# A change to a kernel

A Trainium2 kernel in raw Bass. Each change is traced through the code before it is run; then its result is given, and at the end why.

## The reference

~~~python
import numpy as np
import jax
import jax.numpy as jnp
def _softmax(x, axis=-1):
    return jax.nn.softmax(x, axis=axis)
def _gelu(x):
    return jax.nn.gelu(x, approximate=True)
def _silu(x):
    return jax.nn.silu(x)
def _sigmoid(x):
    return jax.nn.sigmoid(x)
def _layernorm(x, axis=-1, eps=1e-05):
    m = jnp.mean(x, axis=axis, keepdims=True)
    v = jnp.var(x, axis=axis, keepdims=True)
    return (x - m) / jnp.sqrt(v + eps)
def _scatter_add(tgt, idx, src, axis=0):
    return tgt.at[idx].add(src)
def _segment_sum(src, seg, n):
    return jax.ops.segment_sum(src, seg, n)
kernel_name = 'mk_cond_resid_d1_seqx_r4_9cdeb0'
def setup_inputs(seed: int=0):
    np.random.seed(seed)
    _w = jnp.asarray
    def _rec_inputs():
        import jax
        import jax.numpy as jnp
        _rk = jax.random.key(seed)
        x = -0.0003929 + 0.9999 * jax.random.normal(jax.random.fold_in(_rk, 1), (64, 64, 256), jnp.float32)
        _lenS = 64 - jax.random.randint(jax.random.fold_in(_rk, 7), (64,), 0, max(1, 64 // 4) + 1, jnp.int32)
        _lenS2 = 64 - jax.random.randint(jax.random.fold_in(_rk, 8), (64,), 0, max(1, 64 // 4) + 1, jnp.int32)
        itok_B_0_63 = jax.random.randint(jax.random.fold_in(_rk, 11), (64,), 0, 64, jnp.int32)
        return (x, itok_B_0_63)
    x, itok_B_0_63 = _rec_inputs()
    def _L0_cond_setup():
        import jax, jax.numpy as jnp
        import numpy as np
        NUM_CATEGORIES = 64
        INPUT_DIM = 256
        HIDDEN_DIM = 256
        B = 64
        S = 64
        key = jax.random.key(seed)
        kx, kc, kw = jax.random.split(key, 3)
        x = jax.random.normal(kx, (B, S, INPUT_DIM), dtype=jnp.float32)
        cat_ids = jax.random.randint(kc, (B,), 0, NUM_CATEGORIES, dtype=jnp.int32)
        W = 0.02 * jax.random.normal(kw, (NUM_CATEGORIES, INPUT_DIM, HIDDEN_DIM), dtype=jnp.float32)
        b = jnp.zeros((NUM_CATEGORIES, HIDDEN_DIM), dtype=jnp.float32)
        return {'x': x, 'cat_ids': cat_ids, 'W': W, 'b': b}
    _L0_cond_all = _L0_cond_setup()
    _L0_cond_in = {k: v for k, v in _L0_cond_all.items() if k in ('W', 'b')}
    del _L0_cond_all
    return {'x': x, 'itok_B_0_63': itok_B_0_63, 'L0_cond_W': _L0_cond_in['W'], 'L0_cond_b': _L0_cond_in['b']}
def reference(x, itok_B_0_63, L0_cond_W, L0_cond_b):
    import jax
    import jax.numpy as jnp
    def _L0_cond_ref(x, cat_ids, W, b):
        import jax, jax.numpy as jnp
        import numpy as np
        NUM_CATEGORIES = 64
        INPUT_DIM = 256
        HIDDEN_DIM = 256
        B = 64
        S = 64
        selected_W = W[cat_ids]
        selected_b = b[cat_ids]
        out = jnp.einsum('bsd,bdh->bsh', x, selected_W) + selected_b[:, None, :]
        return out
    x = x + _L0_cond_ref(x, itok_B_0_63, L0_cond_W, L0_cond_b)
    return x
_drawn_inputs = setup_inputs
def setup_inputs(seed=0):
    import zlib
    import numpy as np
    out = dict(_drawn_inputs(seed))
    spreads = {'L0_cond_b': (0.0, 0.1)}
    factors = {}
    for name, (base, spread) in spreads.items():
        noise = np.random.default_rng([zlib.crc32(name.encode()), seed]).standard_normal(out[name].shape)
        drawn = base * np.exp(spread * noise) if base else spread * noise
        out[name] = jnp.asarray(drawn.astype(out[name].dtype))
    for name, factor in factors.items():
        out[name] = (out[name] * factor).astype(out[name].dtype)
    return out
~~~

## The kernel

This version passes the check below.

~~~python
import concourse.bass as bass
from concourse import mybir
from contextlib import ExitStack
def conditional_residual(nc, x, cat_ids, w, bias, out):
    f32, bf16, i32 = mybir.dt.float32, mybir.dt.bfloat16, mybir.dt.int32
    ALU = mybir.AluOpType
    ACT = mybir.ActivationFunctionType
    P = 128
    B, S, D = x.shape
    C, _, H = w.shape
    E = D // P
    J = 2
    G = P * J // S
    M = P // G
    GROUPS = B // G
    PAIRS = GROUPS // 2
    XT_RING = 2
    IDLE = 18
    IDLE_AGAIN = 7
    COPIERS = ((0, (0,)), (1, (0, 1)), (0, (1,)))
    LANDED = GROUPS // 2
    OUT_BANKS = 6
    IN_FLIGHT = 16
    DIRECT = 2 * G
    OWN = DIRECT // G
    PARTS = 3
    BAND = 32
    TILES = P // 32
    HALVES = BAND // G // TILES
    BANDS = B // BAND
    MATRIX = E * H
    ABSENT = C * D * H
    TOP = 189
    NOTHING = B
    UNREAD = B + 1
    UNREADS = 4
    x_dram = x.rearrange("(g b) (s j) d -> (b s) g (j d)", b=G, j=J)
    out_dram = out.rearrange("(g b) (s j) d -> (b s) g (j d)", b=G, j=J)
    with ExitStack() as ctx:
        def sb(name, shape, dt):
            return ctx.enter_context(nc.sbuf_tensor(name, shape, dt))
        def ps(name, shape, dt):
            return ctx.enter_context(nc.psum_tensor(name, shape, dt))
        def sem(name):
            return ctx.enter_context(nc.semaphore(name))
        w_sb = sb("w_sb", [P, (UNREAD + 2 * UNREADS) * MATRIX], f32)
        x_sb = sb("x_sb", [P, GROUPS, J, D], f32)
        xt_sb = sb("xt_sb", [P, XT_RING, 2, J, E, P], f32)
        ids_row = sb("ids_row", [1, DIRECT], i32)
        ids_all = sb("ids_all", [C, B], i32)
        ids_diagonal = sb("ids_diagonal", [B, B], f32)
        ids_col = sb("ids_col", [B, 1], f32)
        ahead = sb("ahead", [B, GROUPS, G], f32)
        may_serve = sb("may_serve", [B, B], f32)
        same = sb("same", [B, B], bf16)
        exponent = sb("exponent", [B, 1], i32)
        weight = sb("weight", [B, 1], i32)
        counters = sb("counters", [B, 33], bf16)
        base_row = sb("base_row", [1, B], f32)
        source_row = sb("source_row", [1, B], i32)
        ones = sb("ones", [B, 33], bf16)
        served = sb("served", [33, B], f32)
        first_exponent = sb("first_exponent", [33, B], i32)
        own_slot = sb("own_slot", [33, B], f32)
        to_unread = sb("to_unread", [33, B], f32)
        aside = sb("aside", [33, B], f32)
        copy_row = sb("copy_row", [33, 2, B // 2, 2], i32)
        category = sb("category", [C, 1], f32)
        off_diagonal = sb("off_diagonal", [P, P], f32)
        ident = sb("ident", [P, P], f32)
        idle = sb("idle", [P, H], bf16)
        table = sb("table", [C, H], f32)
        has_category = sb("has_category", [C, BANDS, TILES, PARTS + 1, HALVES, G], f32)
        rest = sb("rest", [P, BANDS, H], f32)
        head = sb("head", [P, BANDS, H], bf16)
        bias_parts = sb("bias_parts", [P, BANDS, H], bf16)
        row = sb("row", [P, 1], i32)
        row_in_tile = sb("row_in_tile", [P, 1], i32)
        row_in_part = sb("row_in_part", [P, 1], i32)
        without_head = sb("without_head", [P, 1], f32)
        without_both = sb("without_both", [P, 1], f32)
        batch_row = sb("batch_row", [P, HALVES * G], i32)
        batch_here = sb("batch_here", [P, HALVES * G], bf16)
        own_rows = sb("own_rows", [P, HALVES * G, M], bf16)
        xt_ps = ps("xt_ps", [P, 2, J, E, P], f32)
        out_ps = [ps(f"out_ps{n}", [P, J, H], f32) for n in range(OUT_BANKS)]
        count_ps = out_ps[3]
        served_ps = out_ps[2]
        gather_ps = [out_ps[4 + n][:, 0, :] for n in range(BANDS)]
        ids_row_loaded = sem("ids_row_loaded")
        ids_loaded = sem("ids_loaded")
        ids_col_made = sem("ids_col_made")
        table_loaded = sem("table_loaded")
        ahead_made = sem("ahead_made")
        exponent_made = sem("exponent_made")
        off_diagonal_made = sem("off_diagonal_made")
        category_made = sem("category_made")
        row_made = sem("row_made")
        row_step = sem("row_step")
        batch_row_made = sem("batch_row_made")
        has_category_cleared = sem("has_category_cleared")
        shares_made = sem("shares_made")
        counters_step = sem("counters_step")
        may_serve_made = sem("may_serve_made")
        ident_made = sem("ident_made")
        base_made = sem("base_made")
        same_made = sem("same_made")
        counted = sem("counted")
        source_made = sem("source_made")
        ones_made = sem("ones_made")
        idle_made = sem("idle_made")
        nothing_made = sem("nothing_made")
        slot_numbers_made = sem("slot_numbers_made")
        slots_step = sem("slots_step")
        slots_made = sem("slots_made")
        own_rows_made = sem("own_rows_made")
        has_category_made = sem("has_category_made")
        bias_gathered = sem("bias_gathered")
        split_step = sem("split_step")
        bias_split = sem("bias_split")
        x_head_loaded = [sem(f"x_head_loaded{g}") for g in range(4)]
        x_loaded = [sem(f"x_loaded{m}") for m in range(PAIRS)]
        w_loaded = [sem(f"w_loaded{n}") for n in range(B)]
        w_copied = [sem("w_copied_by_act"), sem("w_copied_by_dve"), sem("w_copied_by_pool")]
        transposed = sem("transposed")
        xt_ready = sem("xt_ready")
        multiplied = sem("multiplied")
        added = sem("added")
        stored = sem("stored")
        block = ctx.enter_context(nc.Block())
        def values(eng, row, top):
            return nc.values_load_multi_w_load_instructions(
                row, engines=[eng.engine], min_val=0, max_val=top,
                skip_runtime_bounds_check_because="made on the chip from category numbers, which are below C")[1]
        def slot(at):
            return w_sb[:, bass.ds(at, MATRIX)]
        def load_x_head(eng, g):
            eng.dma_start(x_sb[:, g].rearrange("p j d -> p (j d)"), x_dram[:, g]).then_inc(x_head_loaded[g], 16)
        def load_x(eng, m):
            eng.dma_start(x_sb[:, 2 * m:2 * m + 2].rearrange("p g j d -> p g (j d)"),
                          x_dram[:, 2 * m:2 * m + 2]).then_inc(x_loaded[m], 16)
        def rows_ps(g, j):
            bank = g if g < GROUPS - 1 else g + j
            return out_ps[bank % OUT_BANKS][:, j]
        def matrix(n):
            return w_sb[:, n * MATRIX:(n + 1) * MATRIX]
        def place_weights(eng, copy, mine, g):
            if g == OWN:
                eng.wait_ge(slots_made, 2)
                eng.wait_ge(nothing_made, 1)
            for n in range(0 if g == OWN else (g - 1) * G, g * G):
                eng.wait_ge(w_loaded[n], 16)
            by_half, at = COPIERS[mine]
            slots = values(eng, copy_row[32:33, by_half, 2 * g + at[0]:2 * g + at[-1] + 1].rearrange("o i k -> o (i k)"),
                           (UNREAD + 2 * UNREADS - 1) * MATRIX)
            for i in range(len(at)):
                copied = len(at) * (g - OWN) + i
                reused = UNREADS * len(at) // 2
                if copied >= reused:
                    eng.wait_ge(w_copied[mine], copied - reused + 1)
                copy(slot(slots[2 * i + 1]), slot(slots[2 * i])).then_inc(w_copied[mine], 1)
        @block.sync
        def _(sp):
            sp.dma_start(ids_row[:, :], cat_ids[0:DIRECT].rearrange("(o b) -> o b", o=1)).then_inc(ids_row_loaded, 16)
            sp.dma_start(ids_all[:, :], cat_ids.rearrange("(o b) -> o b", o=1).to_broadcast([C, B])).then_inc(ids_loaded, 16)
            def load_matrix(n, at, **how):
                if n >= IN_FLIGHT:
                    sp.wait_ge(w_loaded[n - IN_FLIGHT], 16)
                sp.dma_start(w_sb[:, n * MATRIX:(n + 1) * MATRIX], bass.AP(w.tensor, at, [[MATRIX, P], [1, MATRIX]]), **how).then_inc(w_loaded[n], 16)
            sp.wait_ge(ids_row_loaded, 16)
            for g in range(OWN):
                ids = values(sp, ids_row[0:1, g * G:(g + 1) * G], C - 1)
                for b in range(G):
                    load_matrix(g * G + b, ids[b] * (D * H))
                if g == 0:
                    load_x_head(sp, 3)
            sp.wait_ge(source_made, 1)
            for start, end in ((DIRECT, 16), (16, 32), (32, 48), (48, 64)):
                sources = values(sp, source_row[0:1, start:end], C * ABSENT)
                for n in range(start, end):
                    load_matrix(n, sources[n - start], bounds_check="skip_entire_dma")
                    m, at = divmod(n, 2 * G)
                    if at == G - 1 and m + 1 < PAIRS:
                        load_x(sp, m + 1)
            for m in range(PAIRS - 2):
                sp.wait_ge(added, 2 * m + 2)
                sp.dma_start(out_dram[:, 2 * m:2 * m + 2], x_sb[:, 2 * m:2 * m + 2].rearrange("p g j d -> p g (j d)")).then_inc(stored, 16)
            for g in range(GROUPS - 4, GROUPS - 1):
                sp.wait_ge(added, g + 1)
                sp.dma_start(out_dram[:, g], x_sb[:, g].rearrange("p j d -> p (j d)")).then_inc(stored, 16)
            for j in range(J):
                sp.wait_ge(added, GROUPS + j)
                sp.dma_start(out_dram[:, GROUPS - 1, j * D:(j + 1) * D], x_sb[:, GROUPS - 1, j]).then_inc(stored, 16)
            sp.wait_ge(stored, 16 * (PAIRS - 2 + 3 + J))
        @block.scalar
        def _(act):
            for g in range(3):
                load_x_head(act, g)
            act.dma_start(table[:, :], bias).then_inc(table_loaded, 16)
            def copy(dst, src):
                return nc.scalar.activation(dst, src, ACT.Copy)
            def copy_transposes(m):
                act.wait_ge(transposed, 2 * m + 2)
                if m >= XT_RING:
                    act.wait_ge(multiplied, 2 * (m - XT_RING) + 2)
                copy(xt_sb[:, m % XT_RING].rearrange("p g j e s -> p (g j e s)"), xt_ps[:].rearrange("p g j e s -> p (g j e s)")).then_inc(xt_ready, 1)
            copy_transposes(0)
            placed = OWN
            for m in range(PAIRS - 1):
                copy_transposes(m + 1)
                until = 2 * m + (4 if m == 0 else 5)
                for g in range(placed, min(until, GROUPS)):
                    place_weights(act, copy, 0, g)
                placed = until
        @block.gpsimd
        def _(pool):
            def count(out, columns, step, multiplier, base=0):
                return nc.gpsimd.iota(out, pattern=[[step, columns]], base=base, channel_multiplier=multiplier,
                                      allow_small_or_imprecise_dtypes=True)
            nc.gpsimd.iota(ahead[:], pattern=[[G, GROUPS], [0, G]], base=0, channel_multiplier=-1,
                           allow_small_or_imprecise_dtypes=True).then_inc(ahead_made, 1)
            count(exponent[:], 1, 0, -2, TOP).then_inc(exponent_made, 1)
            count(off_diagonal[:], P, -1, 1).then_inc(off_diagonal_made, 1)
            count(category[:], 1, 0, 1).then_inc(category_made, 1)
            count(row[:], 1, 0, 1).then_inc(row_made, 1)
            count(batch_row[:], HALVES * G, 1, 0).then_inc(batch_row_made, 1)
            nc.gpsimd.memset(has_category[:], 0.0).then_inc(has_category_cleared, 1)
            nc.gpsimd.iota(own_slot[:], pattern=[[MATRIX, B]], base=0, channel_multiplier=0,
                           allow_small_or_imprecise_dtypes=True).then_inc(slot_numbers_made, 1)
            nc.gpsimd.iota(to_unread[:], pattern=[[-2 * UNREADS * MATRIX, B // UNREADS // 2], [0, 2 * UNREADS]],
                           base=UNREAD * MATRIX, channel_multiplier=0, allow_small_or_imprecise_dtypes=True).then_inc(slot_numbers_made, 1)
            nc.gpsimd.memset(w_sb[:, NOTHING * MATRIX:(NOTHING + 1) * MATRIX], 0.0).then_inc(nothing_made, 1)
            for g in range(OWN, GROUPS):
                place_weights(pool, nc.gpsimd.tensor_copy, 2, g)
        @block.vector
        def _(dve):
            nc.vector.memset(idle[:], 0.0).then_inc(idle_made, 1)
            nc.vector.memset(counters[:], 0.0).then_inc(counters_step, 1)
            nc.vector.memset(ones[:], 1.0).then_inc(ones_made, 1)
            dve.wait_ge(exponent_made, 1)
            nc.vector.tensor_scalar(weight[:], exponent[:], 23, None, ALU.logical_shift_left).then_inc(counters_step, 1)
            dve.wait_ge(counters_step, 2)
            nc.vector.memset(counters[:, 0:1], 1.0).then_inc(counters_step, 1)
            nc.vector.tensor_copy(counters[:, 32:33], weight[:].bitcast(f32)).then_inc(counters_step, 1)
            dve.wait_ge(off_diagonal_made, 1)
            nc.vector.tensor_scalar(ident[:], off_diagonal[:], 0.0, None, ALU.is_equal).then_inc(ident_made, 1)
            dve.wait_ge(ahead_made, 1)
            nc.vector.tensor_scalar(may_serve[:], ahead[:].rearrange("p g b -> p (g b)"), 1.0, None, ALU.is_ge).then_inc(may_serve_made, 1)
            dve.wait_ge(row_made, 1)
            nc.vector.tensor_scalar(row_in_tile[:], row[:], P // TILES - 1, None, ALU.bitwise_and).then_inc(row_step, 1)
            nc.vector.tensor_scalar(row_in_part[:], row[:], HALVES * G - 1, None, ALU.bitwise_and).then_inc(row_step, 1)
            dve.wait_ge(batch_row_made, 1)
            dve.wait_ge(row_step, 2)
            nc.vector.tensor_scalar(without_head[:], row_in_tile[:], float(HALVES * G), -1.0, ALU.is_ge, ALU.mult).then_inc(shares_made, 1)
            nc.vector.tensor_scalar(without_both[:], row_in_tile[:], float(2 * HALVES * G), -1.0, ALU.is_ge, ALU.mult).then_inc(shares_made, 1)
            nc.vector.tensor_tensor(batch_here[:], batch_row[:], row_in_part[:].to_broadcast([P, HALVES * G]), ALU.is_equal).then_inc(row_step, 1)
            dve.wait_ge(row_step, 3)
            nc.vector.tensor_copy(own_rows[:], batch_here[:].unsqueeze(2).to_broadcast([P, HALVES * G, M])).then_inc(own_rows_made, 1)
            dve.wait_ge(may_serve_made, 1)
            dve.wait_ge(ids_loaded, 16)
            dve.wait_ge(ident_made, 1)
            nc.vector.tensor_tensor_reduce(out=ids_diagonal[:], in0=ids_all[0:B, :], in1=ident[0:B, 0:B], scale=1.0, scalar=0.0,
                                           op0=ALU.mult, op1=ALU.add, accum_out=ids_col[:]).then_inc(ids_col_made, 1)
            dve.wait_ge(ids_col_made, 1)
            nc.vector.scalar_tensor_tensor(out=same[:], in0=ids_all[0:B, :], scalar=ids_col[:, 0:1], in1=may_serve[:],
                                           op0=ALU.is_equal, op1=ALU.mult).then_inc(same_made, 1)
            nc.vector.tensor_scalar(base_row[:], ids_all[0:1, :], float(D * H), None, ALU.mult).then_inc(base_made, 1)
            dve.wait_ge(base_made, 1)
            dve.wait_ge(counted, 1)
            nc.vector.scalar_tensor_tensor(out=source_row[:], in0=count_ps[0:1, 0, 0:B], scalar=float(ABSENT), in1=base_row[:],
                                           op0=ALU.mult, op1=ALU.add).then_inc(source_made, 1)
            dve.wait_ge(category_made, 1)
            dve.wait_ge(has_category_cleared, 1)
            for n in range(BANDS):
                ids = ids_all[:, n * BAND:(n + 1) * BAND].rearrange("c (half tile b) -> c tile half b", half=HALVES, tile=TILES)
                for part in range(PARTS):
                    nc.vector.tensor_scalar(has_category[:, n, :, part], ids, category[:, 0:1], None, ALU.is_equal).then_inc(has_category_made, 1)
            nc.vector.tensor_scalar(served[32:33, :], count_ps[32:33, 0, 0:B], 2.0 ** (TOP - 127 - 2 * NOTHING), None,
                                    ALU.add).then_inc(slots_step, 1)
            dve.wait_ge(slot_numbers_made, 2)
            dve.wait_ge(counted, 2)
            nc.vector.scalar_tensor_tensor(out=aside[32:33, :], in0=served_ps[32:33, 0, 0:B], scalar=0.0, in1=to_unread[32:33, :],
                                           op0=ALU.is_equal, op1=ALU.mult).then_inc(slots_step, 1)
            dve.wait_ge(slots_step, 2)
            nc.vector.tensor_scalar(first_exponent[32:33, :], served[32:33, :].bitcast(i32), 23, None,
                                    ALU.logical_shift_right).then_inc(slots_step, 1)
            nc.vector.tensor_tensor(copy_row[32:33, :, :, 1], aside[32:33, :].rearrange("o (i half) -> o half i", half=2),
                                    own_slot[32:33, :].rearrange("o (i half) -> o half i", half=2), ALU.add).then_inc(slots_made, 1)
            dve.wait_ge(slots_step, 3)
            nc.vector.tensor_scalar(copy_row[32:33, :, :, 0], first_exponent[32:33, :].rearrange("o (i half) -> o half i", half=2),
                                    -float(MATRIX // 2), float(TOP * MATRIX // 2), ALU.mult, ALU.add).then_inc(slots_made, 1)
            def split_bias(n):
                step = 3 * n
                dve.wait_ge(bias_gathered, n + 1)
                nc.vector.tensor_copy(head[:, n], gather_ps[n]).then_inc(split_step, 1)
                dve.wait_ge(shares_made, 2)
                dve.wait_ge(split_step, step + 1)
                nc.vector.scalar_tensor_tensor(out=rest[:, n], in0=head[:, n], scalar=without_head[:, 0:1], in1=gather_ps[n],
                                               op0=ALU.mult, op1=ALU.add).then_inc(split_step, 1)
                dve.wait_ge(split_step, step + 2)
                nc.vector.tensor_copy(head[:, n], rest[:, n]).then_inc(split_step, 1)
                dve.wait_ge(split_step, step + 3)
                nc.vector.scalar_tensor_tensor(out=bias_parts[:, n], in0=head[:, n], scalar=without_both[:, 0:1], in1=rest[:, n],
                                               op0=ALU.mult, op1=ALU.add).then_inc(bias_split, 1)
            def add_x(g):
                if g < GROUPS - 1:
                    dve.wait_ge(multiplied, g + 1)
                    nc.vector.tensor_tensor(x_sb[:, g], out_ps[g % OUT_BANKS][:], x_sb[:, g], ALU.add).then_inc(added, 1)
                else:
                    for j in range(J):
                        dve.wait_ge(multiplied, GROUPS + j)
                        nc.vector.tensor_tensor(x_sb[:, g, j], rows_ps(g, j), x_sb[:, g, j], ALU.add).then_inc(added, 1)
            for n in range(BANDS):
                split_bias(n)
            placed = OWN
            for g in range(GROUPS):
                add_x(g)
                until = g + (3 if g < LANDED else 4)
                for to_place in range(placed, min(until, GROUPS)):
                    place_weights(dve, nc.vector.tensor_copy, 1, to_place)
                placed = until
        @block.tensor
        def _(pe):
            def transpose_pair(m):
                if m > 0:
                    pe.wait_ge(xt_ready, m)
                for half in range(2):
                    if m < 2:
                        pe.wait_ge(x_head_loaded[2 * m + half], 16)
                    else:
                        pe.wait_ge(x_loaded[m], 16)
                    for j in range(J):
                        for e in range(E):
                            made = nc.tensor.transpose(xt_ps[:, half, j, e, :], x_sb[:, 2 * m + half, j, e::E], ident[:])
                    made.then_inc(transposed, 1)
            def own_bias(g, first=True):
                band, half, tile = g * G // BAND, g // TILES % HALVES, g % TILES
                rows = slice(tile * P // TILES, (tile + 1) * P // TILES)
                if g >= OUT_BANKS:
                    pe.wait_ge(added, g - OUT_BANKS + 1)
                if g == GROUPS - 1:
                    last_bias(0)
                    return None
                return nc.tensor.matmul(out_ps[g % OUT_BANKS][:], own_rows[rows, half * G:(half + 1) * G, :],
                                        bias_parts[rows, band, :].unsqueeze(1).to_broadcast([P // TILES, J, H]),
                                        start=first, stop=not first, skip_group_check=True)
            def last_bias(j):
                band, half, tile = BANDS - 1, HALVES - 1, TILES - 1
                rows = slice(tile * P // TILES, P)
                pe.wait_ge(added, GROUPS - OUT_BANKS + j)
                nc.tensor.matmul(rows_ps(GROUPS - 1, j), own_rows[rows, half * G:(half + 1) * G, :], bias_parts[rows, band, :],
                                 start=True, stop=False, skip_group_check=True)
            def products(g, bias_first=True):
                pe.wait_ge(xt_ready, g // 2 + 1)
                for b in range(G):
                    pe.wait_ge(w_loaded[g * G + b], 16)
                if g >= OWN:
                    for copied, (_, at) in zip(w_copied, COPIERS):
                        pe.wait_ge(copied, len(at) * (g - OWN + 1))
                for j in range(J):
                    for e in range(E):
                        for b in range(G):
                            made = nc.tensor.matmul(rows_ps(g, j)[b * M:(b + 1) * M],
                                                    xt_sb[:, g // 2 % XT_RING, g % 2, j, e, b * M:(b + 1) * M],
                                                    matrix(g * G + b)[:, e * H:(e + 1) * H],
                                                    start=not bias_first and j == 0 and e == 0,
                                                    stop=bias_first and e == E - 1, skip_group_check=True)
                    if g == GROUPS - 1 or (bias_first and j == J - 1):
                        made.then_inc(multiplied, 1)
            def idle_products(times):
                for _ in range(times):
                    nc.tensor.matmul(out_ps[0][:, 0, :], idle[:, 0:P], idle[:], start=True, stop=True)
            def gather_bias(n):
                pe.wait_ge(has_category_made, PARTS * (n + 1))
                nc.tensor.matmul(gather_ps[n], has_category[:, n].rearrange("c t p f b -> c (t p f b)"), table[:],
                                 start=True, stop=True).then_inc(bias_gathered, 1)
            pe.wait_ge(idle_made, 1)
            idle_products(IDLE)
            pe.wait_ge(counters_step, 4)
            pe.wait_ge(same_made, 1)
            nc.tensor.matmul(count_ps[0:33, 0, 0:B], counters[:], same[:], start=True, stop=True).then_inc(counted, 1)
            pe.wait_ge(ones_made, 1)
            nc.tensor.matmul(served_ps[0:33, 0, 0:B], ones[:], same[:], start=True, stop=True).then_inc(counted, 1)
            pe.wait_ge(ident_made, 1)
            transpose_pair(0)
            pe.wait_ge(table_loaded, 16)
            for n in range(BANDS):
                gather_bias(n)
            idle_products(IDLE_AGAIN)
            products(0, False)
            transpose_pair(1)
            pe.wait_ge(own_rows_made, 1)
            pe.wait_ge(bias_split, BANDS)
            own_bias(0, False).then_inc(multiplied, 1)
            for g in range(1, TILES):
                own_bias(g)
            products(1)
            for m in range(1, PAIRS):
                products(2 * m)
                if m + 1 < PAIRS:
                    transpose_pair(m + 1)
                if m % 2 == 1 and m + 1 < PAIRS:
                    for g in range(2 * m + 2, 2 * m + 2 + TILES):
                        own_bias(g)
                if m == PAIRS - 2:
                    last_bias(1)
                products(2 * m + 1)
_INS = ["x", "itok_B_0_63", "L0_cond_W", "L0_cond_b"]
def kernel(**inputs):
    import numpy as np
    import concourse.bacc as bacc
    from concourse import mybir as mb
    from concourse.bass_utils import run_bass_kernel_spmd
    nc = bacc.Bacc("TRN2", target_bir_lowering=False, num_devices=1)
    arrays, args = {}, []
    for name in _INS:
        a = np.ascontiguousarray(inputs[name])
        arrays[f"in_{name}"] = a
        args.append(nc.dram_tensor(f"in_{name}", a.shape, mb.dt.from_np(a.dtype), kind="ExternalInput").ap())
    shape, dtype = inputs["x"].shape, np.dtype("float32")
    out = nc.dram_tensor("out", shape, mb.dt.from_np(dtype), kind="ExternalOutput").ap()
    conditional_residual(nc, *args, out)
    return run_bass_kernel_spmd(nc, [arrays], core_ids=[0]).results[0]["out"]
~~~

## The check

Each version is built for the chip and then run in the instruction-level simulator with its race detector on. The run must end, and the outputs must be finite and agree with the reference within bounds. A version can fail by a data race, a semaphore race, a deadlock, NaN or inf, wrong values, a read of memory that it has not written, or a refusal by the build. The simulator fills memory that was never written with NaN and refuses most reads of bytes that still belong to an earlier tile. The race detector takes semaphore waits and drains, with what follows from them, as order. Queue order serves between TensorE's matmuls and transposes, except in the row-tile case below; on another engine it does not order a compute instruction's write after an earlier compute instruction's read, whatever the distance. It also counts as data races, when nothing orders them, two engines on one PSUM bank and 32-partition quadrant, reads included; two matmuls from different row tiles of one tiling mode into one bank and quadrant; and two Pool instructions in which different Q7 cores both read or both write the same 16 partitions, the cores being counted from each operand's start partition. A wait on an engine's compute instruction covers its earlier compute instructions. Most reads of SBUF or PSUM bytes last written under another tensor's name are refused, padding included.

## Change 1, to the kernel above

~~~diff
--- before.py
+++ after.py
@@ -21,6 +21,7 @@
     LANDED = GROUPS // 2
     OUT_BANKS = 6
     IN_FLIGHT = 16
+    LAST_PARTS = 2
     DIRECT = 2 * G
     OWN = DIRECT // G
     PARTS = 3
@@ -29,6 +30,8 @@
     HALVES = BAND // G // TILES
     BANDS = B // BAND
     MATRIX = E * H
+    LAST_STEPS = [(j, slice(0, H)) for j in range(J - 1)]
+    LAST_STEPS += [(J - 1, slice(part * H // LAST_PARTS, (part + 1) * H // LAST_PARTS)) for part in range(LAST_PARTS)]
     ABSENT = C * D * H
     TOP = 189
     NOTHING = B
@@ -120,7 +123,7 @@
         bias_split = sem("bias_split")
         x_head_loaded = [sem(f"x_head_loaded{g}") for g in range(4)]
         x_loaded = [sem(f"x_loaded{m}") for m in range(PAIRS)]
-        w_loaded = [sem(f"w_loaded{n}") for n in range(B)]
+        w_loaded = [sem(f"w_loaded{g}") for g in range(GROUPS)]
         w_copied = [sem("w_copied_by_act"), sem("w_copied_by_dve"), sem("w_copied_by_pool")]
         transposed = sem("transposed")
         xt_ready = sem("xt_ready")
@@ -148,8 +151,8 @@
             if g == OWN:
                 eng.wait_ge(slots_made, 2)
                 eng.wait_ge(nothing_made, 1)
-            for n in range(0 if g == OWN else (g - 1) * G, g * G):
-                eng.wait_ge(w_loaded[n], 16)
+            for earlier in range(0 if g == OWN else g - 1, g):
+                eng.wait_ge(w_loaded[earlier], 16 * G)
             by_half, at = COPIERS[mine]
             slots = values(eng, copy_row[32:33, by_half, 2 * g + at[0]:2 * g + at[-1] + 1].rearrange("o i k -> o (i k)"),
                            (UNREAD + 2 * UNREADS - 1) * MATRIX)
@@ -164,9 +167,9 @@
             sp.dma_start(ids_row[:, :], cat_ids[0:DIRECT].rearrange("(o b) -> o b", o=1)).then_inc(ids_row_loaded, 16)
             sp.dma_start(ids_all[:, :], cat_ids.rearrange("(o b) -> o b", o=1).to_broadcast([C, B])).then_inc(ids_loaded, 16)
             def load_matrix(n, at, **how):
-                if n >= IN_FLIGHT:
-                    sp.wait_ge(w_loaded[n - IN_FLIGHT], 16)
-                sp.dma_start(w_sb[:, n * MATRIX:(n + 1) * MATRIX], bass.AP(w.tensor, at, [[MATRIX, P], [1, MATRIX]]), **how).then_inc(w_loaded[n], 16)
+                if n >= IN_FLIGHT and n % G == 0:
+                    sp.wait_ge(w_loaded[(n - IN_FLIGHT) // G], 16 * G)
+                sp.dma_start(w_sb[:, n * MATRIX:(n + 1) * MATRIX], bass.AP(w.tensor, at, [[MATRIX, P], [1, MATRIX]]), **how).then_inc(w_loaded[n // G], 16)
             sp.wait_ge(ids_row_loaded, 16)
             for g in range(OWN):
                 ids = values(sp, ids_row[0:1, g * G:(g + 1) * G], C - 1)
@@ -188,10 +191,11 @@
             for g in range(GROUPS - 4, GROUPS - 1):
                 sp.wait_ge(added, g + 1)
                 sp.dma_start(out_dram[:, g], x_sb[:, g].rearrange("p j d -> p (j d)")).then_inc(stored, 16)
-            for j in range(J):
-                sp.wait_ge(added, GROUPS + j)
-                sp.dma_start(out_dram[:, GROUPS - 1, j * D:(j + 1) * D], x_sb[:, GROUPS - 1, j]).then_inc(stored, 16)
-            sp.wait_ge(stored, 16 * (PAIRS - 2 + 3 + J))
+            for step, (j, columns) in enumerate(LAST_STEPS):
+                sp.wait_ge(added, GROUPS + step)
+                sp.dma_start(out_dram[:, GROUPS - 1, j * D + columns.start:j * D + columns.stop],
+                             x_sb[:, GROUPS - 1, j, columns]).then_inc(stored, 16)
+            sp.wait_ge(stored, 16 * (PAIRS - 2 + 3 + len(LAST_STEPS)))
         @block.scalar
         def _(act):
             for g in range(3):
@@ -307,9 +311,10 @@
                     dve.wait_ge(multiplied, g + 1)
                     nc.vector.tensor_tensor(x_sb[:, g], out_ps[g % OUT_BANKS][:], x_sb[:, g], ALU.add).then_inc(added, 1)
                 else:
-                    for j in range(J):
-                        dve.wait_ge(multiplied, GROUPS + j)
-                        nc.vector.tensor_tensor(x_sb[:, g, j], rows_ps(g, j), x_sb[:, g, j], ALU.add).then_inc(added, 1)
+                    for step, (j, columns) in enumerate(LAST_STEPS):
+                        dve.wait_ge(multiplied, GROUPS + step)
+                        nc.vector.tensor_tensor(x_sb[:, g, j, columns], rows_ps(g, j)[:, columns], x_sb[:, g, j, columns],
+                                                ALU.add).then_inc(added, 1)
             for n in range(BANDS):
                 split_bias(n)
             placed = OWN
@@ -339,7 +344,8 @@
                 if g >= OUT_BANKS:
                     pe.wait_ge(added, g - OUT_BANKS + 1)
                 if g == GROUPS - 1:
-                    last_bias(0)
+                    for j in range(J):
+                        last_bias(j)
                     return None
                 return nc.tensor.matmul(out_ps[g % OUT_BANKS][:], own_rows[rows, half * G:(half + 1) * G, :],
                                         bias_parts[rows, band, :].unsqueeze(1).to_broadcast([P // TILES, J, H]),
@@ -352,21 +358,23 @@
                                  start=True, stop=False, skip_group_check=True)
             def products(g, bias_first=True):
                 pe.wait_ge(xt_ready, g // 2 + 1)
-                for b in range(G):
-                    pe.wait_ge(w_loaded[g * G + b], 16)
                 if g >= OWN:
                     for copied, (_, at) in zip(w_copied, COPIERS):
                         pe.wait_ge(copied, len(at) * (g - OWN + 1))
+                pe.wait_ge(w_loaded[g], 16 * G)
                 for j in range(J):
-                    for e in range(E):
-                        for b in range(G):
-                            made = nc.tensor.matmul(rows_ps(g, j)[b * M:(b + 1) * M],
-                                                    xt_sb[:, g // 2 % XT_RING, g % 2, j, e, b * M:(b + 1) * M],
-                                                    matrix(g * G + b)[:, e * H:(e + 1) * H],
-                                                    start=not bias_first and j == 0 and e == 0,
-                                                    stop=bias_first and e == E - 1, skip_group_check=True)
-                    if g == GROUPS - 1 or (bias_first and j == J - 1):
-                        made.then_inc(multiplied, 1)
+                    parts = LAST_PARTS if g == GROUPS - 1 and j == J - 1 else 1
+                    width = H // parts
+                    for part in range(parts):
+                        for e in range(E):
+                            for b in range(G):
+                                made = nc.tensor.matmul(rows_ps(g, j)[b * M:(b + 1) * M, part * width:(part + 1) * width],
+                                                        xt_sb[:, g // 2 % XT_RING, g % 2, j, e, b * M:(b + 1) * M],
+                                                        matrix(g * G + b)[:, e * H + part * width:e * H + (part + 1) * width],
+                                                        start=not bias_first and j == 0 and e == 0,
+                                                        stop=bias_first and e == E - 1, skip_group_check=True)
+                        if g == GROUPS - 1 or (bias_first and j == J - 1):
+                            made.then_inc(multiplied, 1)
             def idle_products(times):
                 for _ in range(times):
                     nc.tensor.matmul(out_ps[0][:, 0, :], idle[:, 0:P], idle[:], start=True, stop=True)
@@ -402,8 +410,6 @@
                 if m % 2 == 1 and m + 1 < PAIRS:
                     for g in range(2 * m + 2, 2 * m + 2 + TILES):
                         own_bias(g)
-                if m == PAIRS - 2:
-                    last_bias(1)
                 products(2 * m + 1)
 _INS = ["x", "itok_B_0_63", "L0_cond_W", "L0_cond_b"]
 def kernel(**inputs):
~~~

### Trace

1. The hunks in order.
- `LAST_PARTS = 2` and `LAST_STEPS`: with J=2, H=256 the list is (0, 0:256), (1, 0:128), (1, 128:256).
- `w_loaded`: 64 semaphores become 16, one per group of G=4 matrices.
- `place_weights`: waits on `w_loaded[earlier]` for `16 * G` = 64.
- `load_matrix`: throttle wait only when `n % G == 0`, increments go to `w_loaded[n // G]`.
- SP tail: three last stores of group 15, final `stored` wait altered.
- `add_x`: group 15 in three adds.
- `own_bias(15)`: calls `last_bias(0)` and `last_bias(1)`.
- `products`: the `w_loaded` wait moves after `w_copied`; for g=15, j=1 the columns are produced in two parts, each incrementing `multiplied`.
- The call of `last_bias(1)` at m=6 is removed.

2. Constants: E=2, M=32, GROUPS=16, PAIRS=8, OWN=2, OUT_BANKS=6, MATRIX=512. Each `out_ps` tensor is [128, 2, 256] f32, 2048 bytes per partition, exactly one bank.

3. Can a shared `w_loaded[g]` be met by the wrong DMAs? Four DMAs each add 16, 64 in total. The Trainium skill's DMA page warns that two DMAs in flight sharing one semaphore can satisfy an intermediate threshold early. Every wait here (`place_weights`, `load_matrix`, `products`) asks for 64, the whole sum, and no fifth DMA uses that semaphore. Only all four complete transfers meet it. A skipped DMA must still deliver its 16, a dependence that the former per-matrix wait of 16 also had. The full sum closes this.

4. Throttle trips: n=16 waits on group 0 at 64; n=20 on group 1; n=60 on group 11. All were issued at least 13 DMAs earlier, since group 0 holds n=0..3. For n=17..19 no wait exists, but the wait at n=16 already covered all of group 0. In flight at most 16. No cycle arises, because SP's loading loop waits only on loads and on `source_made`.

5. `place_weights`: g=2 waits groups 0 and 1 (formerly n=0..7); g=7 waits group 6 (formerly 24..27); g=15 waits group 14 (formerly 56..59). The coverage is identical. In `products`, swapping two waits on the same queue before the same matmuls changes nothing about what precedes them.

6. Does the earlier `last_bias(1)` deadlock? The loop at m=5 runs after `products(10)`: `own_bias` for 12, 13, 14, 15. `own_bias(15)` waits `added` >= 10, then `last_bias(0)` waits 10 and `last_bias(1)` waits `GROUPS - OUT_BANKS + 1` = 11. `added`=11 comes from `add_x(10)`, which waits `multiplied` >= 11, raised by `products(10)`, already issued. Before it, the vector queue places groups through 12, needing loads of group 11 and its own copies; SP issues those independently of `added`. PE stalls but goes on.

7. Is bank 4 free at that point? `rows_ps(15, 1)` uses bank (15+1)%6 = 4, whose last occupant is group 10. `added` >= 11 says that group 10 was read. Groups 11 to 14 use banks 5, 0, 1, 2. The start flag clears bits in bank 4 only, and nothing live remains there. `own_bias(10)` came from row tile 2 and `last_bias(1)` from row tile 3, but the `added` wait, through `multiplied`, orders them. `last_bias(0)` writes bank 3, a different bank. No fault, and the bias is in place before `products(15)`.

8. Values in the split: part 0 writes `rows_ps(15,1)[b*32:(b+1)*32, 0:128]` from matrix columns e*256 to e*256+128; part 1 takes e*256+128 to e*256+256. Both e slices accumulate, starts are false, and the bits were set by `last_bias(1)` over all 256 columns. The arithmetic is right.

9. Counts: `multiplied` stands at 15 after group 14; group 15 raises it to 16 (j=0), 17 (j=1, part 0), 18 (part 1). `add_x(15)` waits 16, 17, 18. `added` likewise becomes 16, 17, 18, matching SP's `GROUPS + step`. Stores: 6 + 3 + 3 = 12, and the final wait is 192. The DRAM ranges are 0:256, 256:384 and 384:512, complete and disjoint.

10. Which banks are touched while the last parts overlap? For step 0 vector reads bank 15%6 = 3 while PE goes on to bank 4: separate banks. For step 1 vector runs `dve.wait_ge(multiplied, 17)` and then reads `rows_ps(15, 1)[:, 0:128]`, bank 4, partitions 0..127. After the increment to 17, PE proceeds directly to part 1: the loop body has no wait between parts. Its eight matmuls write `rows_ps(15, 1)[b*32:(b+1)*32, 128:256]`, again bank 4, in all four quadrants.

11. Does any line order these two? PE's last waits are at the head of `products(15)`: `xt_ready` >= 8, `w_copied`, and `w_loaded[15]`. None concerns the step-1 add. Vector waits 17, which covers part 0 only; part 1 signals 18. So the read of columns 0:128 and the writes of columns 128:256 are unordered. Disjoint columns do not help: the Trainium skill's PSUM page says TensorE and VectorE on one bank and 32-partition quadrant collide even at disjoint columns. The check counts this as a data race.

12. Weighing: the shared load semaphores, the earlier bias, counts and values all hold. The single fault is the PE/vector conflict in bank 4 at the end of group 15, present on every schedule because no wait exists between the parts. Nothing earlier was found to fail. The race detector is expected to report a PSUM bank conflict between the second add of group 15 and the part-1 matmuls.

Verdict before the run: it fails with a data race (chance of passing: 4 in 100).

### Result

The version failed with a data race.

~~~text
PsumBankConflict: PSUM bank conflict (core 0): DVE READ(out_ps4) and the earlier PE WRITE(out_ps4) both use PSUM bank 6, partitions 0-31, and nothing orders them: the earlier instruction is PE instruction #371 and engine DVE is only synchronized with PE instructions through #366.
Prior Instruction I-1947 :  PE Matmult out=[dt.float32@out_ps4_set+384:[[512, 32], [1, 128]]] in=[dt.float32@w_sb_set+31104:[[37376, 128], [1, 128]], dt.float32@xt_sb_set+1920:[[2048, 128], [1, 32]]] start_tensor_calc=False stop_tensor_calc=True tile_size=(128, 32) tile_position=(0, 0) 
Current Instruction I-1453 : DVE TensorTensor wait:S[multiplied]>=17 out=[dt.float32@x_sb_set+7936:[[8192, 128], [1, 128]]] in=[dt.float32@out_ps4_set+256:[[512, 128], [1, 128]], dt.float32@x_sb_set+7936:[[8192, 128], [1, 128]]] op=AluOpType.add  update:S[added]++1
~~~

## Trying a fix

Steps 10 and 11 found it. PE instruction #371, I-1947, is a part-1 product at out_ps4+384; I-1453 is the add at out_ps4+256 behind multiplied>=17, which reaches only #366. Both use PSUM bank 6. Part 1 needs its own accumulator, out_ps5, with its own bias.

~~~diff
--- before.py
+++ after.py
@@ -143,6 +143,6 @@
             eng.dma_start(x_sb[:, 2 * m:2 * m + 2].rearrange("p g j d -> p g (j d)"),
                           x_dram[:, 2 * m:2 * m + 2]).then_inc(x_loaded[m], 16)
-        def rows_ps(g, j):
-            bank = g if g < GROUPS - 1 else g + j
+        def rows_ps(g, j, part=0):
+            bank = g if g < GROUPS - 1 else g + j + part
             return out_ps[bank % OUT_BANKS][:, j]
         def matrix(n):
@@ -314,5 +314,5 @@
                     for step, (j, columns) in enumerate(LAST_STEPS):
                         dve.wait_ge(multiplied, GROUPS + step)
-                        nc.vector.tensor_tensor(x_sb[:, g, j, columns], rows_ps(g, j)[:, columns], x_sb[:, g, j, columns],
+                        nc.vector.tensor_tensor(x_sb[:, g, j, columns], rows_ps(g, j, step - j)[:, columns], x_sb[:, g, j, columns],
                                                 ALU.add).then_inc(added, 1)
             for n in range(BANDS):
@@ -351,9 +351,9 @@
                                         bias_parts[rows, band, :].unsqueeze(1).to_broadcast([P // TILES, J, H]),
                                         start=first, stop=not first, skip_group_check=True)
-            def last_bias(j):
+            def last_bias(j, part=0):
                 band, half, tile = BANDS - 1, HALVES - 1, TILES - 1
                 rows = slice(tile * P // TILES, P)
-                pe.wait_ge(added, GROUPS - OUT_BANKS + j)
-                nc.tensor.matmul(rows_ps(GROUPS - 1, j), own_rows[rows, half * G:(half + 1) * G, :], bias_parts[rows, band, :],
+                pe.wait_ge(added, GROUPS - OUT_BANKS + j + part)
+                nc.tensor.matmul(rows_ps(GROUPS - 1, j, part), own_rows[rows, half * G:(half + 1) * G, :], bias_parts[rows, band, :],
                                  start=True, stop=False, skip_group_check=True)
             def products(g, bias_first=True):
@@ -369,5 +369,5 @@
                         for e in range(E):
                             for b in range(G):
-                                made = nc.tensor.matmul(rows_ps(g, j)[b * M:(b + 1) * M, part * width:(part + 1) * width],
+                                made = nc.tensor.matmul(rows_ps(g, j, part)[b * M:(b + 1) * M, part * width:(part + 1) * width],
                                                         xt_sb[:, g // 2 % XT_RING, g % 2, j, e, b * M:(b + 1) * M],
                                                         matrix(g * G + b)[:, e * H + part * width:e * H + (part + 1) * width],
@@ -411,4 +411,6 @@
                     for g in range(2 * m + 2, 2 * m + 2 + TILES):
                         own_bias(g)
+                if m == PAIRS - 2:
+                    last_bias(J - 1, 1)
                 products(2 * m + 1)
 _INS = ["x", "itok_B_0_63", "L0_cond_W", "L0_cond_b"]
~~~

The three last steps now use out_ps3, out_ps4 and out_ps5, so no add shares a bank with running products. Group 11 used out_ps5 last, and the new bias waits for added >= 12. The risk is a deadlock, but at m = 6 products(11) is already issued, so add_x(11) can finish. Groups 12 to 14 use other banks, no count of multiplied or added changes, and the bias covers all columns. A pass is likely. Chance of passing: 93 in 100.

The patched version passed the check.

The run bears out the cause, and the patch cures the fault: the parts lie in `out_ps4` and `out_ps5`. The patched version was not run on a chip. "Part 1 needs its own accumulator" is too strong; a wait for `added >= 17` between the parts would also order them, without the overlap. The price is one more bias product behind `added >= 12`. `last_bias(J - 1, 1)` fixes two parts, so a larger `LAST_PARTS` needs mending there.

## Why change 1 failed

The deciding rule stands in the check and on the Trainium skill's PSUM page: two engines on one bank and 32-partition quadrant conflict, even at disjoint columns. Before the change the two steps of group 15 used different tensors, `out_ps[3]` and `out_ps[4]`, and each add waited for all products of its half.

A chip is exposed too: that page's measured TensorE-write against VectorE-read collisions raise `PSUM_COLLISION`, and colliding reads mostly return wrong data. Whether these short streams overlap in time was not run, but it is likely.

The trace in hindsight. The forecast of the trace was right, and steps 10 and 11 decided it.

The "bank 4" of steps 7, 10 and 12 is the tensor index, `out_ps4`, which the message places in bank 6.

Step 3 leaned on skipped DMAs still delivering 16, which no line of the code shows; as that step says, the first kernel, which passed, leaned on it too. The patched version keeps the shared `w_loaded[g]` waits at `16 * G`, the wait order in `products` and the earlier `last_bias(1)`, so the doubts of steps 3 to 7 are settled for this check.

To carry over. When a final PSUM result is split so that another engine can drain one part early, check that the part still being written by TensorE lies in another bank or another 32-partition quadrant, or that a wait orders the read and those writes; disjoint columns of one bank are not enough.
